# A change to a kernel

A Trainium2 kernel in raw Bass. Each change is traced through the code before it is run; then its result is given, and at the end why.

## The inputs

From the reference program:

~~~python
kernel_name = 'mk_vit_tower_cls_d1_tok_img768_r4_edfae6'
~~~

The reference program's inputs, by name, type and shape:

~~~text
x: float32 [16, 96, 96, 3]
cls_tok: float32 [1, 1, 192]
L0_tok_W: float32 [768, 192]
L0_tok_b: float32 [192]
L0_tok_pos_emb: float32 [36, 192]
L0_attn_w_attn: float32 [192, 576]
L0_attn_b_attn: float32 [576]
L0_attn_w_proj: float32 [192, 192]
L0_attn_b_proj: float32 [192]
L0_attn_w_mem: float32 [192, 384]
L0_attn_b_mem: float32 [384]
L0_attn_w_alpha: float32 [384, 192]
L0_attn_b_alpha: float32 [192]
L0_attn_memory_features: float32 [1, 100, 192]
L0_ffn_v_w: float32 [192]
L0_ffn_v_b: float32 []
L0_ffn_gate_w: float32 [192, 8]
L0_ffn_gate_b: float32 [8]
L0_ffn_w1: float32 [8, 192, 768]
L0_ffn_b1: float32 [8, 768]
L0_ffn_w2: float32 [8, 768, 192]
L0_ffn_b2: float32 [8, 192]
L0_ffn_out_w: float32 [2, 192]
L0_ffn_out_b: float32 [192]
L0_ffn_bk_scale: float32 [192]
~~~

## The kernel

This version passes the check below. Parts that the changes do not touch are left out, as marked.

~~~python
from contextlib import ExitStack
import concourse.bass as bass
from concourse import mybir
ALU = mybir.AluOpType
ACT = mybir.ActivationFunctionType
F32 = mybir.dt.float32
U32 = mybir.dt.uint32
I32 = mybir.dt.int32
BF16 = mybir.dt.bfloat16
AX_X = mybir.AxisListType.X
P = 128
# ... lines 12 to 38 stand in the diff
    FM = F // P
    U = B // 2
    with ExitStack() as ctx:
        def sb(name, shape, dt=F32):
            return ctx.enter_context(nc.sbuf_tensor(name, shape, dt))
        def sem(name):
            return ctx.enter_context(nc.semaphore(name))
        ps = ctx.enter_context(nc.psum_tensor("ps", [P, 8, 512], F32))
# ... lines 47 to 49 left out
        for name, width in CONSTS:
            named[name] = (at, at + width)
            at += width
        cst = sb("cst", [P, at])
        def const(name, rows=P):
            return cst[0:rows, named[name][0]:named[name][1]]
# ... lines 56 to 69 stand in the diff
        mv = sb("mv", [P, T, 2])
        eps = sb("eps", [P, T])
        half = sb("half", [P, T])
        rstd = sb("rstd", [P, T])
        xT = sb("xT", [P, 2, N])
        XR = B * 2 * S
        xrf = sb("xr", [P, 2 * XR + P])
        xr = xrf[:, 0:2 * XR].rearrange("p (m b r s) -> p m b r s", m=2, b=B, r=2)
        wsb = sb("wsb", [P, 16 * D + 2 * E + 2])
        wcol = [0]
        def weights(halves, n):
            c = wcol[0]
            wcol[0] += halves * n
            return wsb[:, c:c + halves * n].rearrange("p (a n) -> p a n", a=halves)
        wm = weights(2, 2 * D)
        wa = weights(2, 3 * D)
        wal = weights(4, D)
        wp = weights(2, D)
        gv = weights(2, E)
        vw = weights(2, 1)
        q = sb("q", [P, 2, N + 64])
        mid = sb("mid", [P, 2 * HH * N])
        kd = mid[:, :].rearrange("p (m j n) -> p m j n", m=2, j=HH)
        xg = mid[:, 0:NB * DS].rearrange("p (b n) -> p b n", b=NB)
        mf = sb("mf", [M, D])
        mT = sb("mT", [P, 2, M])
        mkd = sb("mkd", [P, 2, HH, M])
        mvz = sb("mvz", [P, NH, 32])
        NE_ = 4
        Eb = sb("Eb", [P, NE_, 512])
# ... lines 100 to 105 left out
        aT = sb("aT", [P, 2, N])
        a1T = sb("a1T", [P, 2, N])
        th = sb("th", [H, 2, 2, P])
        df = sb("df", [H, 2, 2, P])
        fT = sb("fT", [P, 2, N])
        lg = sb("lg", [P, T, E])
        m8 = sb("m8", [P, T, 8])
        i8 = sb("i8", [P, T, 8], U32)
# ... lines 114 to 118 left out
        ohs = sb("ohs", [P, T, E], BF16)
        trib = sb("trib", [P, P], BF16)
        oneb = sb("oneb", [P, P], BF16)
# ... lines 122 to 137 left out
        zero = sb("zero", [P, DS])
        comb = sb("comb", [P, 2, T, E])
        vrow = sb("vrow", [1, N])
        vrev = sb("vrev", [1, N])
        ar = sb("ar", [2 * B, S])
        asg = sb("asg", [2 * B, S])
        dre = sb("dre", [2 * B, S, 2])
        dsq = sb("dsq", [2 * B, 2])
        dn = sb("dn", [2 * B, 1])
        dri = sb("dri", [2 * B, 1])
        one32 = sb("one32", [2 * B, 1])
        bw = sb("bw", [B, S, 2])
        z = sb("z", [B, S, 2])
        zz = sb("zz", [B, S, 2])
        zn = sb("zn", [B, S])
        zr = sb("zr", [B, S])
        ft = sb("ft", [B, 2, S])
        R = E + 3
        feats = sb("feats", [R, N])
        ow = sb("ow", [R, D])
        bk = sb("bk", [R, D])
        W1 = early[:, 0:NW * 2 * F].rearrange("p (w a f) -> p w a f", w=NW, a=2)
        W2 = early[:, NW * 2 * F:NW * 2 * F + NW * FM * D].rearrange("p (w m n) -> p w m n", w=NW, m=FM)
        XT = sb("XT", [P, 2, 2, P])
# ... lines 162 to 168 stand in the diff
        xs_rows = xs_dram.rearrange("b p n -> (b p) n")
        sums = nc.dram_tensor("sums", [1 + N + P, D], F32).ap()
# ... lines 171 to 200 stand in the diff
        s_ag = sem("mean_and_variance")
        s_ve = sem("variance_plus_eps")
        s_rstd = sem("rstd_ready")
        s_xn = sem("tokens_normalised")
        s_xt = sem("tokens_transposed")
        s_xtc_a = sem("tokens_copied_by_act")
# ... lines 207 to 224 left out
        s_oc = {kind: sem(f"heads_copied_{kind}") for kind in ("self", "mem")}
# ... lines 226 to 248 left out
        s_w1 = [sem(f"hidden_weights_landed{i}") for i in range(NW)]
        s_w2 = [sem(f"output_weights_landed{i}") for i in range(NW)]
# ... lines 251 to 272 left out
        UNITS = []
# ... lines 274 to 279 left out
        for kind, _, _ in UNITS:
# ... lines 281 to 283 left out
        assert sum(1 for kind, _, _ in UNITS if kind == "mem") == 3 * T
# ... lines 285 to 289 left out
        LAST_UNIT = [max(i for i in range(NU) if UNITS[i][:1] + UNITS[i][1:2] == ("mem", t)
                         or i in SELF and 2 * S * UNITS[i][1] < P * t + ROWS[t]) for t in range(T)]
# ... lines 292 to 313 left out
        PAIRS = [-(-(P * t + ROWS[t]) // (2 * S)) for t in range(T)]
        def last_probs(i):
            return act_use["probs", i, 1 if UNITS[i][0] == "self" else 0]
        GROUPS = ((range(0, 3), slice(0, 3 * P)), (range(3, T), slice(3 * P, N)))
# ... lines 318 to 323 left out
        def repeated(m, a):
            b = slice(a * B // 2, (a + 1) * B // 2)
            return xr[:, m, b, :, :], xT[:, m, :].rearrange("p (b s) -> p b s", b=B)[:, b, None, :].broadcast_to([P, B // 2, 2, S])
        def unit_shape(i):
            kind, a, _ = UNITS[i]
            return (P, NH, S) if kind == "self" else (ROWS[a], 4, M)
# ... lines 330 to 336 stand in the diff
            m = ROWS[t]
            n = slice(P * t, P * t + m)
            eng.wait_ge(s_oc["self"], PAIRS[t])
            eng.wait_ge(s_oc["mem"], t + 1)
            eng.tensor_tensor(df[:, t % 2, :, 0:m], aT[0:H, :, n], a1T[0:H, :, n], ALU.subtract).then_inc(s_df, 1)
            eng.tensor_tensor(fT[0:H, :, n], aT[0:H, :, n], a1T[0:H, :, n], ALU.add).then_inc(s_df, 1)
        def blend(eng, t):
            m = ROWS[t]
            n = slice(P * t, P * t + m)
            eng.wait_ge(s_abr, act_use["blend", t] + 1)
            eng.wait_ge(s_df, 2 * t + 2)
            eng.tensor_tensor(df[:, t % 2, :, 0:m], th[:, t % 2, :, 0:m], df[:, t % 2, :, 0:m], ALU.mult).then_inc(s_fu, 1)
            eng.wait_ge(s_fu, t + 1)
# ... lines 350 to 379 stand in the diff
            sp.wait_ge(s_set, filled("bk"))
            sp.dma_start(bk[E:R, :], bk_scale.rearrange("(a n) -> a n", a=1).broadcast_to([3, D])).then_inc(s_ow, 16)
            def load_w1(b):
                w = b % NW
                e = nc.sync.value_load(ebi[0:1, b:b + 1], min_val=0, max_val=E - 1)
                if b >= NW:
                    sp.wait_ge(s_h1, 2 * (b - NW + 1))
                sp.dma_start(W1[0:H, w, :, :], w1[bass.DynSlice(e, 1)].rearrange("e (a p) f -> p (e a) f", p=H)).then_inc(s_w1[w], 16)
                sp.dma_start(W1[H:H + 1, w, 1, :], b1[bass.DynSlice(e, 1)]).then_inc(s_w1[w], 16)
            def load_w2(b):
                w = b % NW
                e = nc.sync.value_load(ebi[0:1, b:b + 1], min_val=0, max_val=E - 1)
                if b >= NW:
                    sp.wait_ge(s_y, b - NW + 1)
                sp.dma_start(W2[:, w, :, :], w2[bass.DynSlice(e, 1)].rearrange("e (m p) n -> p (e m) n", p=P)).then_inc(s_w2[w], 16)
            def load_tokens(b):
                r = nc.sync.value_load(row_i[0:1, b:b + 1], min_val=0, max_val=T * E)
                if b >= 4:
                    sp.wait_ge(s_xg[b % 4], 16 * (b // 4))
                sp.dma_start(xg[:, b, :], xs_dram[bass.DynSlice(r, 1)].rearrange("b p n -> p (b n)")).then_inc(s_xg[b % 4], 16)
            for t in range(T):
                sp.wait_ge(s_dbr, dve_use["proj", t] + 1)
                sp.dma_start(sums[1 + P * t:1 + P * t + ROWS[t], :], h[0:ROWS[t], t, :]).then_inc(s_res, 16)
            sp.wait_ge(s_eb, 1)
            sp.wait_ge(s_w1z, 1)
            load_w1(0)
            sp.wait_ge(s_brow, 1)
            sp.wait_ge(s_sct, 16 * 2 * T)
# ... lines 408 to 414 left out
            for b in range(3, NB):
# ... lines 416 to 418 left out
                if b == 12:
                    sp.wait_ge(s_side, 16 * len(SIDE))
                    sp.dma_start(acc[:, 0:T - 1, :], side[1:1 + P * (T - 1), :].rearrange("(t p) n -> p t n", p=P)).then_inc(s_sld, 16)
                    sp.dma_start(acc[0:ROWS[T - 1], T - 1, :], side[1 + P * (T - 1):1 + N, :]).then_inc(s_sld, 16)
            load_w2(NB - 1)
            sp.wait_ge(s_add, 16 * (NB - len(SIDE)))
            sp.wait_ge(s_acc, 32)
            sp.dma_start(out.rearrange("b s d -> (b s) d"), sums[1:1 + N, :]).then_inc(s_out, 16)
            sp.wait_ge(s_out, 16)
        @block.gpsimd
# ... lines 429 to 447 stand in the diff
            fill(q[:, :, N:N + 64], 0.0)
            fill(xrf[:, 2 * XR:2 * XR + P], 0.0)
            fill(Eb[:, :, 4 * M:], 0.0)
            fill(bk[:, :], 1.0)
            fill(one32[:, :], 1.0)
            fill(lg[:, :, :], 0.0)
            fill(m8[:, :, :], 0.0)
            fill(i8[:, :, :], 0)
            fill(ohs[:, :, :], 0.0)
# ... lines 457 to 462 stand in the diff
            for g, (tiles, _) in enumerate(GROUPS):
                rstd_of(tiles[0], tiles[-1] + 1, g)
            pool.wait_ge(s_rstd, len(GROUPS))
            for rows in (aT, a1T, fT, XT):
                fill(rows[H:P], 2.0 if rows is fT else 1.0)
            pool.wait_ge(s_set, filled("XT"))
            fill(feats[:, :], 1.0)
            fill(zero[:, :], 0.0)
            pool.wait_ge(s_set, filled("zero"))
            pool.dma_start(xs_rows.rearrange("(p b) n -> p b n", p=P), zero[:, None, :].broadcast_to([P, T * E + 1, DS])).then_inc(s_zs, 16)
            pool.dma_start(sums[1 + N:, :], zero[:, 0:D]).then_inc(s_dr, 16)
            pool.dma_start(side[1:1 + P * T, :].rearrange("(p t) n -> p t n", t=T), zero[:, None, 0:D].broadcast_to([P, T, D])).then_inc(s_dr, 16)
            pool.dma_start(side[1 + P * T:, :], zero[0:N + P - P * T, 0:D]).then_inc(s_dr, 16)
            pool.tensor_copy(xk[:, :, :, D], const("token")[:, None, :].broadcast_to([P, 2, T])).then_inc(s_id, 1)
# ... lines 477 to 479 left out
            def divide(i):
                m, nh, w = unit_shape(i)
                pool.wait_ge(s_ri, i + 1)
                e = unit_tile(Eb[:, i % NE_, :], i)
                pool.tensor_tensor(e, e, rs[0:m, i % NE_, 0:nh, None].broadcast_to([m, nh, w]), ALU.mult).then_inc(s_pr, 1)
            def scatter(t, k):
# ... lines 486 to 490 left out
                pool.indirect_dma_start(out=xs_rows, out_offset=bass.IndirectOffsetOnAxis(ap=sli[0:ROWS[t], t, k:k + 1], axis=0),
                                        in_=xk[0:ROWS[t], k, t, :], in_offset=None).then_inc(s_sct, 16)
# ... lines 493 to 508 left out
            for r, v in enumerate((vrow, vrev)):
                pool.dma_start(ar[B * r:B * r + B, :], v[:, :].rearrange("p (b s) -> p b s", b=B)).then_inc(s_ar, 16)
            def added(b):
                return len([a for a in range(b) if (a in SIDE) == (b in SIDE)])
            def add_blocks(b0, b1_):
                for b in range(b0, b1_):
# ... lines 515 to 519 left out
                    pool.indirect_dma_start(out=to, out_offset=bass.IndirectOffsetOnAxis(ap=slot_row[:, b:b + 1], axis=0),
                                            in_=ysb[:, b % 3, :], in_offset=None, compute_op=ALU.add).then_inc(s_to, 16)
# ... lines 522 to 525 left out
            pool.dma_start(bw[:, :, :], dre[B:2 * B, :, :]).then_inc(s_bwd, 16)
            pool.wait_ge(s_z, 1)
            for r in range(2):
                pool.dma_start(feats[E + r:E + r + 1, :].rearrange("p (b s) -> p b s", b=B), ft[:, r, :]).then_inc(s_fe, 16)
            add_blocks(9, 12)
            pool.wait_ge(s_ba, T)
            pool.wait_ge(s_add, 16 * added(12))
            pool.dma_start(sums[1:1 + P * (T - 1), :].rearrange("(t p) n -> p t n", p=P), acc[:, 0:T - 1, :], accum_op=ALU.add).then_inc(s_acc, 16)
            pool.dma_start(sums[1 + P * (T - 1):1 + N, :], acc[0:ROWS[T - 1], T - 1, :], accum_op=ALU.add).then_inc(s_acc, 16)
            pool.wait_ge(s_acc, 32)
# ... lines 536 to 547 stand in the diff
                act.activation(xT[0:H, 1, n], group_bank(g, 1), ACT.Copy).then_inc(s_xtc_a, 1)
            act.wait_ge(s_mt, 1)
            act.wait_ge(s_set, filled("mT"))
            act.activation(mT[0:H, :, :], ps[0:H, 0, 0:256].rearrange("p (a m) -> p a m", a=2)[:, :, 0:M], ACT.Copy).then_inc(s_mtc, 1)
            for a in range(2):
                n = token_half(a)
                act.wait_ge(s_k, 2 * a + 1)
                for j in range(HH):
                    act.activation(kd[:, 0, j, n], ps[:, QK_BANK[a][0], 0:N2], ACT.Copy, scale=headmask[:, j:j + 1]).then_inc(s_kc_a, 1)
                for m in range(2):
                    act.wait_ge(s_q, 2 * a + m + 1)
                    act.activation(q[:, m, n], ps[:, QK_BANK[a][2 + m], 0:N2], ACT.Copy).then_inc(s_qc, 1)
                act.wait_ge(s_xtc_v, a + 1)
                act.activation(*repeated(0, a), ACT.Copy).then_inc(s_xr_a, 1)
                if a == 0:
                    act.wait_ge(s_mkv, 1)
                    for j in range(HH):
                        act.activation(mkd[:, :, j, :], ps[:, 2, 0:256].rearrange("p (a m) -> p a m", a=2)[:, :, 0:M], ACT.Copy,
                                       scale=headmask[:, j:j + 1]).then_inc(s_mkc, 1)
            def exps(i):
                act.wait_ge(s_dbr, dve_use["scores", i] + 1)
                e = unit_tile(Eb[:, i % NE_, :], i)
                act.activation(e, e, ACT.Exp).then_inc(s_exp, 1)
            def copy_probs(i):
                kind, a, g = UNITS[i]
                for r in range(2 if kind == "self" else 1):
# ... lines 574 to 579 left out
                    if kind == "self":
                        act.activation(PTs[:, k % NPT, 0:3 * P], bank[:, 0:3 * P], ACT.Copy).then_inc(s_abr, 1)
                    else:
                        m = ROWS[a]
                        act.activation(PTs[:, k % NPT, :].rearrange("p (c m) -> p c m", c=4)[:, :, 0:m],
                                       bank.rearrange("p (c m) -> p c m", c=4)[:, :, 0:m], ACT.Copy).then_inc(s_abr, 1)
            def halves_bank(u, m):
                return ps[0:H, ACT_BANK[u % 3], 0:2 * P].rearrange("p (a m) -> p a m", a=2)[:, :, 0:m]
            def copy_heads(i):
                kind, a, g = UNITS[i]
                o = ps[0:H, O_BANK, O_COL[kind]:O_COL[kind] + 256].rearrange("p (a m) -> p a m", a=2)
                if kind == "self":
                    w = 2 * S
                    act.wait_ge(s_o, i + 1)
                    act.activation(aT[0:H, :, w * a:w * a + w], o[:, :, 0:w], ACT.Copy).then_inc(s_oc[kind], 1)
                elif g == 2:
                    m = ROWS[a]
                    act.wait_ge(s_o, i + 1)
                    act.activation(a1T[0:H, :, P * a:P * a + m], o[:, :, 0:m], ACT.Copy).then_inc(s_oc[kind], 1)
            def tanh(t):
# ... lines 600 to 603 left out
                act.activation(th[:, t % 2, :, 0:ROWS[t]], halves_bank(u, ROWS[t]), ACT.Tanh, scale=0.5).then_inc(s_abr, 1)
            def copy_tokens(t):
                m = ROWS[t]
                u = act_use["turn", t]
                act.wait_ge(s_abf, u + 1)
                act.activation(xT[0:H, :, P * t:P * t + m], halves_bank(u, m), ACT.Copy).then_inc(s_abr, 1)
                act.activation(xk[0:m, 1, t, 0:D], xk[0:m, 0, t, 0:D], ACT.Copy)
# ... lines 611 to 629 left out
            for b in range(NB):
                act.wait_ge(s_bt, b + 1)
                act.wait_ge(s_set, filled("XT"))
                act.activation(XT[0:H, b % 2, :, :], ps[0:H, 6 + b % 2, 0:256].rearrange("p (a m) -> p a m", a=2), ACT.Copy).then_inc(s_btc, 1)
# ... lines 634 to 638 left out
                                   ACT.Gelu_apprx_tanh).then_inc(s_ge, 1)
        @block.vector
        def _(dve):
            dve.memset(wsb[H:P, :], 0.0).then_inc(s_wz, 1)
            step = {s_sv: 0, s_lgz: 0, s_tk: 0}
            def link(ins, s=s_sv):
# ... lines 645 to 659 stand in the diff
                dve.wait_ge(s_st, T * n + t + 1)
                dve.bn_aggr(mv[0:m, t, :], st6[0:m, t, :]).then_inc(s_ag, 1)
            def normalise_group(g):
                dve.wait_ge(s_rstd, g + 1)
                for t in GROUPS[g][0]:
                    m = ROWS[t]
# ... lines 666 to 674 stand in the diff
                    normalise_group(0)
            def copy_group(g):
                tiles, n = GROUPS[g]
                dve.wait_ge(s_xt, tiles[-1] + 1)
                dve.tensor_copy(xT[0:H, 0, n], group_bank(g, 0)).then_inc(s_xtc_v, 1)
            dve.wait_ge(s_set, filled("xT"))
# ... lines 681 to 683 left out
            for a in range(2):
# ... lines 685 to 690 left out
                if a == 0:
                    dve.wait_ge(s_mkv, 2)
                    dve.wait_ge(s_set, filled("mvz"))
                    mvv = ps[0:M, 0, 0:D].rearrange("p (j a d) -> p j a d", a=2, d=DH)
                    for a in range(2):
                        dve.tensor_copy(mvz[0:M, a::2, DH * a:DH * a + DH], mvv[:, :, a, :]).then_inc(s_mvc, 1)
# ... lines 697 to 701 left out
            def shift(i):
# ... lines 703 to 707 left out
                dve.tensor_tensor(unit_tile(Eb[:, i % NE_, :], i), unit_tile(ps[:, DVE_BANK[u % 3], :], i),
                                  mx[0:m, i % NE_, 0:nh, None].broadcast_to([m, nh, w]), ALU.subtract).then_inc(s_dbr, 1)
            def sums(i):
                m, nh, w = unit_shape(i)
                dve.wait_ge(s_exp, i + 1)
                dve.tensor_reduce(sm[0:m, i % NE_, 0:nh], unit_tile(Eb[:, i % NE_, :], i), AX_X, ALU.add).then_inc(s_sum, 1)
# ... lines 714 to 717 left out
            def mask_values(i):
# ... lines 719 to 722 left out
                dve.tensor_tensor(vbd[:, u % 2, :, :], ps[:, V_BANK, 0:2 * D].rearrange("p (a n) -> p a n", a=2),
                                  vmask[:, None, :].broadcast_to([P, 2, D]), ALU.mult).then_inc(s_vc, 1)
            def project(t):
# ... lines 726 to 728 left out
                dve.scalar_tensor_tensor(out=h[0:m, t, :], in0=ps[0:m, DVE_BANK[u % 3], 0:D], scalar=0.5, in1=h[0:m, t, :],
                                         op0=ALU.mult, op1=ALU.add).then_inc(s_dbr, 1)
                dve.wait_ge(s_dbr, u + 1)
                moments(1, t)
            def normalise(t):
                m = ROWS[t]
                dve.wait_ge(s_rstd, len(GROUPS) + t + 1)
                dve.tensor_scalar(xk[0:m, 0, t, 0:D], h[0:m, t, :], mv[0:m, t, 0:1], rstd[0:m, t:t + 1], ALU.subtract, ALU.mult).then_inc(s_xn, 1)
            def choose(t):
# ... lines 738 to 740 left out
                dve.tensor_copy(lg[0:m, t, :], ps[0:m, DVE_BANK[u % 3], 0:E]).then_inc(s_dbr, 1)
# ... lines 742 to 744 left out
                dve.tensor_tensor(g1[:, t:t + 1], m8[:, t, 1:2], m8[:, t, 0:1], ALU.subtract).then_inc(s_g1, 1)
# ... lines 746 to 748 left out
                dve.tensor_tensor(ohs[:, t, :], oh[:, 0, t, :], oh[:, 1, t, :], ALU.add).then_inc(s_oh, 1)
            def place(t):
# ... lines 751 to 765 left out
                dve.tensor_tensor(xk[:, 1, t, D + 1:D + 2], g2[:, t:t + 1], xk[:, 0, t, D + 1:D + 2], ALU.mult).then_inc(s_xk, 1)
            dve.tensor_copy(trib[:, :], const("before"))
            dve.wait_ge(s_set, len(FILLS))
# ... lines 769 to 797 left out
            route(dve.tensor_tensor(cmp8[:, :, :], nblk[:, None, :].broadcast_to([P, E, E]), const("through").rearrange("p (a e) -> p a e", a=E), ALU.mult))
# ... lines 799 to 809 left out
            dve.tensor_copy(vrev[:, :].rearrange("p (b s) -> p b s", b=B), vrow[:, :].rearrange("p (b s) -> p b s", b=B)[:, :, ::-1]).then_inc(s_vrc, 1)
            for k in range(2):
                route(dve.tensor_tensor(comb[:, k, :, :], oh[:, k, :, :], xk[:, k, :, D + 1:D + 2].broadcast_to([P, T, E]), ALU.mult))
            dve.tensor_tensor(comb[:, 0, :, :], comb[:, 0, :, :], comb[:, 1, :, :], ALU.add).then_inc(s_cb, 1)
            def copy_block(b):
                if b % 4 == 0:
# ... lines 816 to 820 left out
                    dve.tensor_tensor(slot_row[:, n], xg[:, n, D], slot_dummy[:, n], ALU.add).then_inc(s_row, 1)
# ... lines 822 to 827 left out
            dve.wait_ge(s_set, filled("feats"))
            dve.tensor_copy(feats[0:E, :], psf[0:E, 4 * 512:4 * 512 + N]).then_inc(s_ctc, 1)
            dve.wait_ge(s_ar, 32)
            link(dve.tensor_scalar(ar[:, :], ar[:, :], -2.0, None, ALU.add))
            link(dve.tensor_tensor(asg[:, :], ar[:, :], const("alternate", 2 * B), ALU.mult))
            dve.tensor_copy(dre[:, 0, 1:2], one32[:, :])
            link(dve.tensor_copy(dre[:, 0, 0:1], asg[:, 0:1]))
            for n in range(1, S):
# ... lines 836 to 838 left out
                link(dve.tensor_reduce(dn[:, :], dsq[:, :], AX_X, ALU.add))
                link(dve.reciprocal(dri[:, :], dn[:, :]))
                dve.tensor_scalar(dre[:, n, 0:1], dre[:, n - 1, 0:1], dri[:, 0:1], asg[:, n:n + 1], ALU.mult, ALU.add)
                link(dve.tensor_scalar(dre[:, n, 1:2], dre[:, n - 1, 1:2], dri[:, 0:1], 1.0, ALU.mult, ALU.add))
            dve.tensor_tensor(dre[:, :, 0], dre[:, :, 0], const("alternate", 2 * B), ALU.mult).then_inc(s_sn, 1)
            dve.wait_ge(s_bwd, 16)
            rev = bw[:, ::-1, :]
            link(dve.tensor_tensor(z[:, :, :], dre[0:B, :, :], rev, ALU.add))
            link(dve.tensor_tensor(z[:, :, 0], z[:, :, 0], ar[0:B, :], ALU.subtract))
            link(dve.tensor_scalar(z[:, :, 1], z[:, :, 1], -1.0, None, ALU.add))
            link(dve.tensor_tensor(zz[:, :, :], z[:, :, :], z[:, :, :], ALU.mult))
            link(dve.tensor_reduce(zn[:, :], zz[:, :, :], AX_X, ALU.add))
            link(dve.reciprocal(zr[:, :], zn[:, :]))
            link(dve.tensor_tensor(ft[:, :, :], z[:, :, :].rearrange("p s c -> p c s"), zr[:, None, :].broadcast_to([B, 2, S]), ALU.mult))
            dve.tensor_scalar(ft[:, :, :], ft[:, :, :], -10.0, 10.0, ALU.max, ALU.min).then_inc(s_z, 1)
            dve.wait_ge(s_ow, 64)
            dve.tensor_tensor(ow[:, :], ow[:, :], bk[:, :], ALU.mult).then_inc(s_owb, 1)
            for b in range(9, NB):
                if b == 12:
                    for t in range(T):
                        m = ROWS[t]
                        dve.wait_ge(s_sp, t + 1)
                        dve.wait_ge(s_sld, 32)
                        dve.tensor_tensor(acc[0:m, t, :], ps[0:m, 6 + t % 2, 256:256 + D], acc[0:m, t, :], ALU.add).then_inc(s_ba, 1)
                copy_block(b)
        @block.tensor
        def _(pe):
# ... lines 866 to 899 stand in the diff
                for m in range(2):
                    o = ps[:, 2, 128 * m:128 * m + M]
                    pe.matmul(o, wm[:, 0, H * m:H * m + P], mT[:, 0, :], start=True, stop=False)
                    ins = pe.matmul(o, wm[:, 1, H * m:H * m + P], mT[:, 1, :], start=False, stop=True)
                ins.then_inc(s_mkv, 1)
                pe.matmul(ps[0:M, 0, 0:D], mT[:, 0, :], wm[:, 0, D:2 * D], start=True, stop=False)
                pe.matmul(ps[0:M, 0, 0:D], mT[:, 1, :], wm[:, 1, D:2 * D], start=False, stop=True).then_inc(s_mkv, 1)
            for g, (tiles, _) in enumerate(GROUPS):
                for t in tiles:
                    m = ROWS[t]
                    c = P * (t - tiles[0])
                    pe.wait_ge(s_xn, t + 1)
# ... lines 912 to 918 stand in the diff
            ins.then_inc(s_mt, 1)
            pe.wait_ge(s_wat, 32)
            pe.wait_ge(s_h, T)
            for a in range(2):
                if a == 1:
                    memory_products()
                pe.wait_ge(s_xtc_a, a + 1)
                pe.wait_ge(s_xtc_v, a + 1)
                for b, col in enumerate((D, D + H, 0, H)):
# ... lines 928 to 931 left out
                    pe.matmul(o, wa[:, 0, col:col + P], xT[:, 0, token_half(a)], start=True, stop=False)
                    pe.matmul(o, wa[:, 1, col:col + P], xT[:, 1, token_half(a)], start=False, stop=True).then_inc(s_k if b < 2 else s_q, 1)
# ... lines 934 to 946 left out
            def scores(i):
                kind, a, g = UNITS[i]
                s = dve_bank(dve_use["scores", i])
                if kind == "self":
                    for r in range(2):
                        n0 = (2 * a + r) * S
                        for m in range(2):
                            ins = pe.matmul(s[64 * r:64 * r + 64, HH * S * m:HH * S * (m + 1)], q[:, m, n0:n0 + 64],
                                            kd[:, m, :, n0:n0 + S], start=True, stop=True)
                else:
                    rows = ROWS[a]
                    for m, h0, h1, c0_ in (((0, 0, 4, 0),), ((0, 4, 6, 0), (1, 0, 2, 2 * M)), ((1, 2, 6, 0),))[g]:
                        ins = pe.matmul(s[0:rows, c0_:c0_ + (h1 - h0) * M], q[:, m, P * a:P * a + rows], mkd[:, m, h0:h1, :],
                                        start=True, stop=True)
                ins.then_inc(s_dbf, 1)
            def values(i):
# ... lines 963 to 965 left out
                for r in range(2):
                    o = ps[:, V_BANK, D * r:D * (r + 1)]
                    c = (2 * u + r) * 2 * S
                    pe.matmul(o, xrf[:, c:c + P], wa[:, 0, 2 * D:3 * D], start=True, stop=False)
                    ins = pe.matmul(o, xrf[:, XR + c:XR + c + P], wa[:, 1, 2 * D:3 * D], start=False, stop=True)
                ins.then_inc(s_v, 1)
            def transposes(i):
                kind, a, g = UNITS[i]
                e = Eb[:, i % NE_, :]
                pe.wait_ge(s_pr, i + 1)
                for r in range(2 if kind == "self" else 1):
                    o = act_bank(act_use["probs", i, r])
                    if kind == "self":
                        for c in range(3):
                            h0 = 2 * (3 * r + c) * S
                            ins = pe.transpose(o[:, P * c:P * c + P], e[:, h0:h0 + P], ident)
                    else:
                        m = ROWS[a]
                        for c in range(4):
                            ins = pe.transpose(o[:, P * c:P * c + m], e[0:m, c * M:c * M + P], ident[0:m, 0:m])
                    ins.then_inc(s_abf, 1)
            def heads(i):
                kind, a, g = UNITS[i]
                o = ps[:, O_BANK, O_COL[kind]:O_COL[kind] + 256]
# ... lines 990 to 993 left out
                if kind == "self":
                    pe.wait_ge(s_abr, last_probs(i) + 1)
                    pe.wait_ge(s_vc, a + 1)
                    for c in range(6):
                        pt = PTs[:, (PT0[i] + c // 3) % NPT, P * (c % 3):P * (c % 3) + P]
                        for r in range(2):
                            c0_ = (c // 3) * P + r * S
                            ins = pe.matmul(o[32 * (c % 3):32 * (c % 3) + 32, c0_:c0_ + S], vbd[:, a % 2, r, 32 * c:32 * c + 32],
                                            pt[:, 64 * r:64 * r + S], start=True, stop=True)
                else:
                    pe.wait_ge(s_abr, last_probs(i) + 1)
                    m = ROWS[a]
                    pt = PTs[:, PT0[i] % NPT, :]
                    for c in range(4):
                        j = 2 * g + c // 2
                        ins = pe.matmul(o[32 * (j % 3):32 * (j % 3) + 32, (j // 3) * P:(j // 3) * P + m], mvz[:, 4 * g + c, :],
                                        pt[:, P * c:P * c + m], start=(c % 2 == 0), stop=(c % 2 == 1))
                ins.then_inc(s_o, 1)
            def blend(t):
# ... lines 1013 to 1019 stand in the diff
                    c = slice(H * a, H * a + H)
                    z = o[0:H, P * a:P * a + m]
                    for k, (w, x_) in enumerate(((0, aT[:, 0, n]), (1, aT[:, 1, n]), (2, a1T[:, 0, n]), (3, a1T[:, 1, n]))):
                        ins = pe.matmul(z, wal[:, w, c], x_, start=(k == 0), stop=(k == 3))
                ins.then_inc(s_abf, 1)
            def project_tile(t):
                m = ROWS[t]
# ... lines 1027 to 1029 left out
                pe.matmul(o, fT[:, 0, n], wp[:, 0, :], start=True, stop=False)
                pe.matmul(o, fT[:, 1, n], wp[:, 1, :], start=False, stop=True).then_inc(s_dbf, 1)
            def turn(t):
                m = ROWS[t]
                o = act_bank(act_use["turn", t])
                pe.wait_ge(s_xn, T + t + 1)
                pe.transpose(o[0:H, 0:m], xk[0:m, 0, t, 0:H], ident[0:m, 0:m])
                pe.transpose(o[0:H, P:P + m], xk[0:m, 0, t, H:D], ident[0:m, 0:m]).then_inc(s_abf, 1)
            def gate(t):
# ... lines 1039 to 1045 stand in the diff
            def rank(t):
                o = dve_bank(dve_use["rank", t])
                pe.wait_ge(s_oh, t + 1)
                ins = pe.matmul(o[:, 0:E], trib[:, :], ohs[:, t, :], start=True, stop=(t == 0))
                for r in range(t):
                    ins = pe.matmul(o[:, 0:E], oneb[:, :], ohs[:, r, :], start=False, stop=(r == t - 1))
                if t == T - 1:
                    for r in range(T):
                        ins = pe.matmul(o[:, E:2 * E], oneb[:, :], ohs[:, r, :], start=(r == 0), stop=(r == T - 1))
# ... lines 1055 to 1077 left out
            for a in range(2):
                n = slice(a * N2, (a + 1) * N2)
                pe.matmul(ps[0:1, 4 + a, 0:N2], vw[:, 0, :], xT[:, 0, n], start=True, stop=False)
                ins = pe.matmul(ps[0:1, 4 + a, 0:N2], vw[:, 1, :], xT[:, 1, n], start=False, stop=True)
            ins.then_inc(s_vr, 1)
            pe.wait_ge(s_abr, len(act_use))
            for _ in range(4):
                pe.matmul(ps[:, 2, 0:3 * P], ident, cst[:, 0:3 * P], start=True, stop=True)
# ... lines 1086 to 1092 left out
            def spread(b):
# ... lines 1094 to 1096 left out
                for m in range(2):
                    ins = pe.transpose(ps[0:H, 6 + b % 2, P * m:P * m + P], xg[:, b, H * m:H * m + H], ident)
                ins.then_inc(s_bt, 1)
            def hidden(b):
                w = b % NW
                pe.wait_ge(s_w1[w], 32 * (b // NW + 1))
# ... lines 1103 to 1105 left out
                for f in range(FM):
                    o = ps[:, 2 * (b % 2) + f // 3, P * (f % 3):P * (f % 3) + P]
                    pe.matmul(o, W1[:, w, 0, P * f:P * f + P], XT[:, b % 2, 0, :], start=True, stop=False)
                    ins = pe.matmul(o, W1[:, w, 1, P * f:P * f + P], XT[:, b % 2, 1, :], start=False, stop=True)
                    if f % 3 == 2:
                        ins.then_inc(s_h1, 1)
            def outputs(b):
                w = b % NW
                if b >= 2:
                    pe.wait_ge(s_yc, b - 1)
                pe.wait_ge(s_w2[w], 16 * (b // NW + 1))
                o = ps[:, 4 + b % 2, 0:D]
                for f in range(FM):
                    if f % 3 == 0:
                        pe.wait_ge(s_ge, 2 * b + f // 3 + 1)
                    ins = pe.matmul(o, hT[:, b % 2, f, :], W2[:, w, f, :], start=(f == 0), stop=(f == FM - 1))
                ins.then_inc(s_y, 1)
            spread(0)
            for b in range(NB):
# ... lines 1125 to 1133 left out
                if b == 12:
                    pe.wait_ge(s_owb, 1)
                    pe.wait_ge(s_fe, 32)
                    for t in range(T):
                        m = ROWS[t]
                        if t >= 2:
                            pe.wait_ge(s_ba, t - 1)
                        pe.wait_ge(s_btc, 14)
# ... lines 1142 to 1151 stand in the diff
    from concourse import mybir as _mybir
# ... lines 1153 to 1164 stand in the diff
        "ident": p == _np.arange(128),
        "headmask": p // 16 == _np.arange(6),
        "vmask": p // 37 == (_np.arange(192) // 16) % 2,
        "iota": e + 0 * p,
        "blocks_from": 128 * _np.arange(5) + 0 * p,
        "through": (e[None, :] <= e[:, None]).reshape(1, 64) + 0 * p,
        "block": _np.arange(17) + 0 * p,
        "no_token": 100 * (128 * _np.arange(5) + p >= 592),
        "before": p < _np.arange(128),
        "region": 640 * e + 0 * p,
        "token": 128 * _np.arange(5) + p + 1,
        "dummy": 593 + p,
# ... lines 1177 to 1184 stand in the diff
    return r.results[0]["out_0"]
~~~

## The check

Each version is built for the chip and then run in the instruction-level simulator with its race detector on. The run must end, and the outputs must be finite and agree with the reference within bounds. A version can fail by a data race, a semaphore race, a deadlock, NaN or inf, wrong values, a read of memory that it has not written, or a refusal by the build. The simulator fills memory that was never written with NaN and refuses most reads of bytes that still belong to an earlier tile.

## Change 1, to the kernel above

~~~diff
--- before.py
+++ after.py
@@ -12,27 +12,18 @@
 CONSTS = (("ident", 128), ("headmask", 6), ("vmask", 192), ("iota", 8), ("blocks_from", 5), ("through", 64),
           ("block", 17), ("no_token", 5), ("before", 128), ("alternate", 37),
           ("region", 8), ("token", 5), ("dummy", 1))
-def vit_block(nc, x, cls_tok, tok_w, tok_b, pos_emb, w_attn, b_attn, w_proj, b_proj, w_mem, b_mem, w_alpha, b_alpha,
-              memory, v_w, v_b, gate_w, gate_b, w1, b1, w2, b2, out_w, out_b, bk_scale, consts, out):
-    B, IMG, _, CH = x.shape
-    PDIM, D = tok_w.shape
-    GRID = 6
-    PATCH = IMG // GRID
-    NP_ = GRID * GRID
-    S = NP_ + 1
+def vit_block(nc, patches, places, weights_in, biases_in, memory, w1, b1, w2, b2, out_w, out_b, bk_scale, consts, out):
+    B, S, D = out.shape
     N = B * S
+    CK = patches.shape[0]
     N2 = N // 2
     NH, DH = 12, 16
-    M = memory.shape[1]
+    M = memory.shape[0]
     E, _, F = w1.shape
     H = D // 2
     HH = NH // 2
     T = -(-N // P)
     ROWS = [min(P, N - P * t) for t in range(T)]
-    ROW = CH * PATCH
-    IH = 2
-    CK = PDIM // P
-    GW = GRID
     NB = (2 * N - E) // P + E
     DS = D + 2
     NW = 3
@@ -56,14 +47,9 @@
         ident = const("ident")
         headmask = const("headmask")
         vmask = const("vmask")
-        early = sb("early", [P, 2 * PATCH * IMG * CH])
-        xs = early[0:B * GRID, 0:PATCH * IMG * CH].rearrange("p (i j) -> p i j", i=PATCH)
-        xp = early[0:B * GRID, PATCH * IMG * CH:].rearrange("p (g i j) -> p g i j", g=GW, i=PATCH)
-        wt = sb("wt", [P, CK, D])
-        pT = sb("pT", [P, CK, B, S])
-        sel = sb("sel", [S, B, S])
-        pc = sb("pc", [S, D])
-        bb = sb("bb", [S, D])
+        early = sb("early", [P, NW * 2 * F + NW * FM * D])
+        pT = sb("pT", [P, CK, N + D])
+        sel = sb("sel", [S + 1, N + D])
         h = sb("h", [P, T, D])
         xn = sb("xn", [P, T, D])
         st6 = sb("st6", [P, T, 6])
@@ -162,7 +148,7 @@
         hT = sb("hT", [P, 2, FM, P])
         ysb = sb("ysb", [P, 3, D])
         acc = sb("acc", [P, T, D])
-        xk = pT[:, :, :, :].rearrange("p c b s -> p (c b s)")[:, 0:2 * T * DS].rearrange("p (k t n) -> p k t n", k=2, t=T)
+        xk = pT[:, :, :].rearrange("p c n -> p (c n)")[:, 0:2 * T * DS].rearrange("p (k t n) -> p k t n", k=2, t=T)
         slot_dummy = sb("slot_dummy", [P, NB])
         slot_row = sb("slot_row", [P, NB], U32)
         xs_dram = nc.dram_tensor("slots_in", [T * E + 1, P, DS], F32).ap()
@@ -171,30 +157,22 @@
         side = nc.dram_tensor("side", [1 + N + P, D], F32).ap()
         SIDE = range(1, 9, 2)
         s_cst = sem("consts_landed")
-        s_x = [sem(f"image_rows_landed{i}") for i in range(IH)]
-        s_wt = sem("patch_weights_landed")
+        s_x = [sem(f"patches_landed{i}") for i in range(CK)]
         s_pos = sem("positions_landed")
         s_mem = sem("memory_landed")
         s_wat = sem("attn_weights_landed")
         s_wal = sem("alpha_weights_landed")
-        s_gw = sem("gate_weights_landed")
         s_ow = sem("spec_weights_landed")
         s_set = sem("pool_setup")
         s_wz = sem("weight_rows_cleared")
         s_w1z = sem("expert_weight_rows_cleared")
-        s_sel = sem("selector_ready")
-        s_pc = sem("positions_ready")
         s_mt = sem("memory_transposed")
         s_mtc = sem("memory_transposed_copied")
         s_mkv = sem("memory_kv_ready")
         s_mkc = sem("memory_keys_spread")
         s_mvc = sem("memory_values_spread")
-        s_xp = sem("patch_rows_gathered")
         s_xr_a = sem("tokens_repeated_by_act")
         s_xr_v = sem("tokens_repeated_by_dve")
-        s_pt = sem("patches_transposed")
-        s_ptc_a = sem("patches_copied_by_act")
-        s_ptc_v = sem("patches_copied_by_dve")
         s_tok = sem("tokens_summed")
         s_h = sem("tokens_copied")
         s_st = sem("moments_taken")
@@ -330,7 +308,7 @@
         def unit_tile(buf, i):
             m, nh, w = unit_shape(i)
             return buf[0:m, 0:nh * w].rearrange("p (h w) -> p h w", h=nh)
-        FILLS = "bb pT mv eps half mT xT mvz q xrf Eb bk one32 lg m8 i8 ohs oneb aT a1T fT XT feats zero".split()
+        FILLS = "mv eps half mT xT mvz q xrf Eb bk one32 lg m8 i8 ohs oneb aT a1T fT XT feats zero".split()
         def filled(name):
             return FILLS.index(name) + 1
         def half_blend(eng, t):
@@ -350,30 +328,19 @@
             eng.tensor_tensor(fT[0:H, :, n], fT[0:H, :, n], df[:, t % 2, :, 0:m], ALU.add).then_inc(s_ft, 1)
         @block.sync
         def _(sp):
-            xv = x.rearrange("b (g i) j c -> (b g) i (j c)", i=PATCH)
             sp.dma_start(cst[:, :], consts).then_inc(s_cst, 16)
-            for ih in range(IH):
-                sp.dma_start(xs[:, 8 * ih:8 * ih + 8, :], xv[:, 8 * ih:8 * ih + 8, :]).then_inc(s_x[ih], 16)
-            sp.dma_start(wt[:, :, :], tok_w.rearrange("(c p) n -> p c n", p=P)).then_inc(s_wt, 16)
-            def halves(dst, src, s):
-                sp.dma_start(dst, src.rearrange("(a p) n -> p a n", p=H)).then_inc(s, 16)
+            sp.dma_start(sel[:, :], places).then_inc(s_pos, 16)
+            for c in range(CK):
+                sp.dma_start(pT[:, c, :], patches[c]).then_inc(s_x[c], 16)
             def row(dst, src, s):
                 sp.dma_start(dst, src.rearrange("(a n) -> a n", a=1)).then_inc(s, 16)
-            halves(wa[0:H, :, :], w_attn, s_wat)
-            sp.dma_start(mf[:, :], memory[0]).then_inc(s_mem, 16)
-            halves(wm[0:H, :, :], w_mem, s_mem)
+            first = 10 * D
+            sp.dma_start(mf[:, :], memory).then_inc(s_mem, 16)
+            sp.dma_start(wsb[0:H, 0:first], weights_in[:, 0:first]).then_inc(s_wat, 16)
             sp.wait_ge(s_wz, 1)
-            row(wa[H:H + 1, 1, :], b_attn, s_wat)
-            row(wm[H:H + 1, 1, :], b_mem, s_mem)
-            halves(wal[0:H, :, :], w_alpha, s_wal)
-            row(wal[H:H + 1, 3, :], b_alpha, s_wal)
-            halves(wp[0:H, :, :], w_proj, s_wal)
-            row(wp[H:H + 1, 1, :], b_proj, s_wal)
-            halves(gv[0:H, :, :], gate_w, s_gw)
-            row(gv[H:H + 1, 1, :], gate_b, s_gw)
-            for m in range(2):
-                sp.dma_start(vw[0:H, m, :], v_w.rearrange("(p a) -> p a", a=1)[H * m:H * m + H]).then_inc(s_gw, 16)
-            sp.dma_start(vw[H:H + 1, 1, :], v_b).then_inc(s_gw, 16)
+            sp.dma_start(wsb[H:H + 1, 0:first], biases_in[:, 0:first]).then_inc(s_wat, 16)
+            sp.dma_start(wsb[0:H, first:], weights_in[:, first:]).then_inc(s_wal, 16)
+            sp.dma_start(wsb[H:H + 1, first:], biases_in[:, first:]).then_inc(s_wal, 16)
             sp.dma_start(ow[0:E, :], b2).then_inc(s_ow, 16)
             sp.dma_start(ow[E:E + 2, :], out_w).then_inc(s_ow, 16)
             row(ow[E + 2:E + 3, :], out_b, s_ow)
@@ -429,19 +396,9 @@
         def _(pool):
             def fill(dst, value):
                 pool.memset(dst, value).then_inc(s_set, 1)
-            pool.dma_start(pc[0:1, :], cls_tok[0]).then_inc(s_pos, 16)
-            pool.dma_start(pc[1:S, :], pos_emb).then_inc(s_pos, 16)
-            pool.dma_start(bb[1:S, :], tok_b.rearrange("(a n) -> a n", a=1).broadcast_to([NP_, D])).then_inc(s_pos, 16)
-            fill(bb[0:1, :], 0.0)
-            fill(pT[:, :, :, 0:1], 0.0)
-            pool.wait_ge(s_cst, 16)
-            pool.tensor_copy(sel[:, :, :], ident[0:S, None, 0:S].broadcast_to([S, B, S])).then_inc(s_sel, 1)
             fill(mv[:, :, :], 1.0)
             fill(eps[:, :], 1e-5)
             fill(half[:, :], -0.5)
-            pool.wait_ge(s_pos, 48)
-            pool.wait_ge(s_set, filled("bb"))
-            pool.tensor_tensor(pc[:, :], pc[:, :], bb[:, :], ALU.add).then_inc(s_pc, 1)
             fill(mT[:, :, :], 1.0)
             fill(xT[:, :, :], 1.0)
             fill(mvz[:, :, :], 0.0)
@@ -457,6 +414,7 @@
             fill(oneb[:, :], 1.0)
             def rstd_of(t0, t1, n):
                 pool.wait_ge(s_ag, t1 if n < len(GROUPS) else T + t1)
+                pool.wait_ge(s_set, filled("half"))
                 pool.tensor_tensor(rstd[:, t0:t1], mv[:, t0:t1, 1], eps[:, t0:t1], ALU.add).then_inc(s_ve, 1)
                 pool.wait_ge(s_ve, n + 1)
                 pool.tensor_tensor(rstd[:, t0:t1], rstd[:, t0:t1], half[:, t0:t1], ALU.pow).then_inc(s_rstd, 1)
@@ -536,12 +494,9 @@
             add_blocks(12, NB)
         @block.scalar
         def _(act):
-            for n in range(1, 2 * CK, 2):
-                act.wait_ge(s_pt, n + 1)
-                c, g = n // 2, n % 2
-                act.activation(pT[:, c, :, 1:S].rearrange("p b (gh gw) -> p gw b gh", gw=GRID)[:, 3 * g:3 * g + 3],
-                               ps[:, n % 4, 0:3 * B * GRID].rearrange("p (gw b gh) -> p gw b gh", gw=3, b=B),
-                               ACT.Copy).then_inc(s_ptc_a, 1)
+            for t in range(T):
+                act.wait_ge(s_tok, t + 1)
+                act.activation(h[0:ROWS[t], t, :], ps[0:ROWS[t], 3 + t, 0:D], ACT.Copy).then_inc(s_h, 1)
             act.wait_ge(s_set, filled("xT"))
             for g, (tiles, n) in enumerate(GROUPS):
                 act.wait_ge(s_xt, tiles[-1] + 1)
@@ -645,15 +600,6 @@
                 step[s] += 1
                 ins.then_inc(s, 1)
                 dve.wait_ge(s, step[s])
-            for ih in range(IH):
-                dve.wait_ge(s_x[ih], 16)
-                dve.tensor_copy(xp[:, :, 8 * ih:8 * ih + 8, :], xs[:, 8 * ih:8 * ih + 8, :].rearrange("p i (g j) -> p g i j", g=GW)).then_inc(s_xp, 1)
-            dve.wait_ge(s_set, filled("pT"))
-            for n in range(0, 2 * CK, 2):
-                dve.wait_ge(s_pt, n + 1)
-                c, g = n // 2, n % 2
-                dve.tensor_copy(pT[:, c, :, 1:S].rearrange("p b (gh gw) -> p gw b gh", gw=GRID)[:, 3 * g:3 * g + 3],
-                                ps[:, n % 4, 0:3 * B * GRID].rearrange("p (gw b gh) -> p gw b gh", gw=3, b=B)).then_inc(s_ptc_v, 1)
             def moments(n, t):
                 m = ROWS[t]
                 dve.bn_stats(st6[0:m, t, :], h[0:m, t, :]).then_inc(s_st, 1)
@@ -666,9 +612,6 @@
                     dve.tensor_scalar(xn[0:m, t, :], h[0:m, t, :], mv[0:m, t, 0:1], rstd[0:m, t:t + 1], ALU.subtract, ALU.mult).then_inc(s_xn, 1)
             dve.wait_ge(s_set, filled("mv"))
             for t in range(T):
-                m = ROWS[t]
-                dve.wait_ge(s_tok, t + 1)
-                dve.tensor_copy(h[0:m, t, :], ps[0:m, 4 + t % 4, 0:D]).then_inc(s_h, 1)
                 dve.wait_ge(s_h, t + 1)
                 moments(0, t)
                 if t == 3:
@@ -866,34 +809,17 @@
             pe.wait_ge(s_cst, 16)
             for _ in range(4):
                 pe.matmul(ps[:, 7, 0:3 * P], ident, cst[:, 0:3 * P], start=True, stop=True)
-            for n in range(2 * CK):
-                c, g = n // 2, n % 2
-                if n >= 4:
-                    if n % 2:
-                        pe.wait_ge(s_ptc_a, (n - 4) // 2 + 1)
-                    else:
-                        pe.wait_ge(s_ptc_v, (n - 4) // 2 + 1)
-                pe.wait_ge(s_xp, c // (CK // IH) + 1)
-                for a in range(3):
-                    patch = xp[:, 3 * g + a, :, :].rearrange("p i j -> p (i j)")
-                    ins = pe.transpose(ps[:, n % 4, a * 96:a * 96 + 96], patch[:, P * c:P * c + P], ident[0:96, 0:96])
-                ins.then_inc(s_pt, 1)
-            pe.wait_ge(s_sel, 1)
-            pe.wait_ge(s_pc, 1)
-            pe.wait_ge(s_wt, 16)
-            pe.wait_ge(s_ptc_a, CK)
-            pe.wait_ge(s_ptc_v, CK)
-            self_ = sel[:, :, :].rearrange("p b s -> p (b s)")
+            pe.wait_ge(s_pos, 16)
             for t in range(T):
                 m = ROWS[t]
-                if t >= 4:
-                    pe.wait_ge(s_h, t - 3)
-                o = ps[0:m, 4 + t % 4, 0:D]
-                pe.matmul(o, self_[:, P * t:P * t + m], pc[:, :], start=True, stop=False)
-                for c in range(CK):
-                    ins = pe.matmul(o, pT[:, c, :, :].rearrange("p b s -> p (b s)")[:, P * t:P * t + m], wt[:, c, :],
-                                    start=False, stop=(c == CK - 1))
-                ins.then_inc(s_tok, 1)
+                pe.matmul(ps[0:m, 3 + t, 0:D], sel[:, P * t:P * t + m], sel[:, N:N + D], start=True, stop=False)
+            for c in range(CK):
+                pe.wait_ge(s_x[c], 16)
+                for t in range(T):
+                    m = ROWS[t]
+                    ins = pe.matmul(ps[0:m, 3 + t, 0:D], pT[:, c, P * t:P * t + m], pT[:, c, N:N + D], start=False, stop=(c == CK - 1))
+                    if c == CK - 1:
+                        ins.then_inc(s_tok, 1)
             def memory_products():
                 pe.wait_ge(s_mtc, 1)
                 pe.wait_ge(s_xtc_a, 1)
@@ -912,7 +838,7 @@
                     for a in range(2):
                         ins = pe.transpose(group_bank(g, a)[:, c:c + m], xn[0:m, t, H * a:H * a + H], ident[0:m, 0:m])
                     ins.then_inc(s_xt, 1)
-            pe.wait_ge(s_mem, 48)
+            pe.wait_ge(s_mem, 16)
             pe.wait_ge(s_xtc_v, 1)
             for m in range(2):
                 ins = pe.transpose(ps[0:H, 0, 128 * m:128 * m + M], mf[:, H * m:H * m + H], ident[0:M, 0:M])
@@ -1013,7 +939,7 @@
                 m = ROWS[t]
                 n = slice(P * t, P * t + m)
                 o = act_bank(act_use["blend", t])
-                pe.wait_ge(s_wal, 64)
+                pe.wait_ge(s_wal, 32)
                 pe.wait_ge(s_oc["self"], PAIRS[t])
                 pe.wait_ge(s_oc["mem"], t + 1)
                 for a in range(2):
@@ -1039,7 +965,6 @@
                 m = ROWS[t]
                 n = slice(P * t, P * t + m)
                 o = dve_bank(dve_use["gate", t])[0:m, 0:E]
-                pe.wait_ge(s_gw, 80)
                 pe.wait_ge(s_abr, act_use["turn", t] + 1)
                 pe.matmul(o, xT[:, 0, n], gv[:, 0, :], start=True, stop=False)
                 pe.matmul(o, xT[:, 1, n], gv[:, 1, :], start=False, stop=True).then_inc(s_dbf, 1)
@@ -1142,10 +1067,6 @@
                         pe.matmul(ps[0:m, 6 + t % 2, 256:256 + D], feats[:, P * t:P * t + m], ow[:, :], start=True, stop=True).then_inc(s_sp, 1)
                     pe.wait_ge(s_ba, T)
             outputs(NB - 1)
-_INS = ["x", "cls_tok", "L0_tok_W", "L0_tok_b", "L0_tok_pos_emb", "L0_attn_w_attn", "L0_attn_b_attn", "L0_attn_w_proj",
-        "L0_attn_b_proj", "L0_attn_w_mem", "L0_attn_b_mem", "L0_attn_w_alpha", "L0_attn_b_alpha", "L0_attn_memory_features",
-        "L0_ffn_v_w", "L0_ffn_v_b", "L0_ffn_gate_w", "L0_ffn_gate_b", "L0_ffn_w1", "L0_ffn_b1", "L0_ffn_w2", "L0_ffn_b2",
-        "L0_ffn_out_w", "L0_ffn_out_b", "L0_ffn_bk_scale"]
 def kernel(**inputs):
     import numpy as _np
     import concourse.bacc as _bacc
@@ -1153,12 +1074,33 @@
     from concourse.bass_utils import run_bass_kernel_spmd as _run
     nc = _bacc.Bacc("TRN2", target_bir_lowering=False, num_devices=1)
     arrays, args = {}, []
-    for name in _INS:
-        a = _np.ascontiguousarray(inputs[name])
-        if a.ndim == 0:
-            a = a.reshape(1, 1)
+    given = {name: _np.asarray(a, dtype=_np.float32) for name, a in inputs.items()}
+    def give(name, a):
+        a = _np.ascontiguousarray(a)
         arrays[f"in_{name}"] = a
         args.append(nc.dram_tensor(f"in_{name}", a.shape, _mybir.dt.from_np(a.dtype), kind="ExternalInput").ap())
+    tokens, width = 16 * 37, 192
+    x = given["x"].reshape(16, 6, 16, 6, 16, 3).transpose(2, 4, 5, 0, 1, 3).reshape(768, 16, 36)
+    x = _np.concatenate([_np.zeros((768, 16, 1), _np.float32), x], axis=2).reshape(6, 128, tokens)
+    give("patches", _np.concatenate([x, given["L0_tok_W"].reshape(6, 128, width)], axis=2))
+    s = _np.arange(tokens)[None, :] % 37
+    row = _np.arange(38)[:, None]
+    where = _np.where(row < 36, s == row + 1, _np.where(row == 36, s == 0, s > 0)).astype(_np.float32)
+    rows = _np.concatenate([given["L0_tok_pos_emb"], given["cls_tok"][0], given["L0_tok_b"][None, :]], axis=0)
+    give("places", _np.concatenate([where, rows], axis=1))
+    def halves(name, n):
+        w = given[name].reshape(-1, 96, n)
+        return w.transpose(1, 0, 2).reshape(96, -1)
+    def last_half(name, halves_, n):
+        return _np.concatenate([_np.zeros((1, (halves_ - 1) * n), _np.float32), given[name].reshape(1, n)], axis=1)
+    give("weights", _np.concatenate([halves("L0_attn_w_mem", 384), halves("L0_attn_w_attn", 576), halves("L0_attn_w_alpha", 192),
+                                     halves("L0_attn_w_proj", 192), halves("L0_ffn_gate_w", 8), halves("L0_ffn_v_w", 1)], axis=1))
+    give("biases", _np.concatenate([last_half("L0_attn_b_mem", 2, 384), last_half("L0_attn_b_attn", 2, 576),
+                                    last_half("L0_attn_b_alpha", 4, 192), last_half("L0_attn_b_proj", 2, 192),
+                                    last_half("L0_ffn_gate_b", 2, 8), last_half("L0_ffn_v_b", 2, 1)], axis=1))
+    give("memory", given["L0_attn_memory_features"][0])
+    for name in ("w1", "b1", "w2", "b2", "out_w", "out_b", "bk_scale"):
+        give(name, given[f"L0_ffn_{name}"])
     p = _np.arange(128)[:, None]
     e = _np.arange(8)
     tables = {
@@ -1177,8 +1119,7 @@
         "alternate": 1 - 2 * (_np.arange(37) % 2) + 0 * p,
     }
     consts = _np.concatenate([tables[name] for name, _ in CONSTS], axis=1).astype(_np.float32)
-    arrays["in_consts"] = consts
-    args.append(nc.dram_tensor("in_consts", consts.shape, _mybir.dt.float32, kind="ExternalInput").ap())
+    give("consts", consts)
     args.append(nc.dram_tensor("out_0", (16, 37, 192), _mybir.dt.float32, kind="ExternalOutput").ap())
     vit_block(nc, *args)
     r = _run(nc, [arrays], core_ids=[0])
~~~

### Trace

1. The hunks in order.
   - Signature: takes host-packed `patches`, `places`, `weights_in`, `biases_in`; shapes come from `out`, `patches`, `memory`.
   - SBUF: `early` shrinks; `xs`, `xp`, `wt`, `pc`, `bb` go; `pT` becomes [P, CK, N+D], `sel` [S+1, N+D].
   - `xk` alias is rebuilt over the new `pT`.
   - Semaphores: image, selector, patch and gate ones and `s_pc` go; `s_x` becomes one per chunk.
   - `FILLS` loses `bb` and `pT`.
   - Sync: one load for `sel`, six for `pT`, four for `wsb`.
   - Pool: loses `pc`, `bb`, `sel` work and the `s_cst` wait; gains a wait on `filled("half")`.
   - Scalar: copies tokens from banks 3+t to `h`, raising `s_h`.
   - Vector: loses patch gathers and the `h` copy.
   - Tensor: new token loop; `s_mem` 48 to 16, `s_wal` 64 to 32, `s_gw` wait dropped.
   - Host: packs the arrays.

2. Shapes. `out` is (16, 37, 192), so N = 592, T = 5, ROWS = 128 four times and 80, H = 96, CK = 6. `hidden` raises `s_h1` at f%3 == 2 and the loads wait for two per block, so FM = 6 and F = 768. `early` is 3·1536 + 3·6·192 = 8064 words against 9216 before, exactly W1 plus W2. `pT` grows 3552 to 4704 words and `sel` 592 to 784; `wt` (1152), `pc` and `bb` (192 each) go. The net change is -1344 words per partition, so space shrinks.

3. Host tokens. The image reshapes to (b, gh, i, gw, j, c) and transposes to (i, j, c, b, gh, gw). The feature index is i·48 + j·3 + c, which is what the old `xp` gave. The token index gh·6 + gw matches the old `(gh gw)`, with a zero column at s = 0. The weight chunk is reshape(6, 128, 192), the old `(c p)`. In `places`, rows 0 to 35 pick s == row+1, row 36 picks s == 0, row 37 picks s > 0, beside pos_emb, cls and tok_b. The sum equals the old class-token, position and bias term.

4. Host weights. Column order must follow `weights(...)`: wm 4D, wa 6D, wal 4D, wp 2D, gv 2E, vw 2. The concatenation is 768 + 1152 + 768 + 384 + 16 + 2 = 3090 = 16D + 2E + 2. Biases go to the last half of each group, zeros elsewhere in row 96. That row's earlier halves were zero by the memset; same values. The order of `give` calls matches the parameters, `consts` and `out` last.

5. Does the memset of `wsb[H:P]` race with loads? Loads of rows 0:96 are disjoint. Both row-96 loads follow `sp.wait_ge(s_wz, 1)`. Closed.

6. Weight waits. `s_wat` gets 32 from the two loads of columns 0:1920, which hold wm and wa. PE waits `s_wat` 32 before the loop that calls `memory_products()`, so `wm` is covered though `s_mem` now only covers `mf` with its one load of 16. `s_wal` gets 32; `blend` waits 32. Gate and value weights lost their wait: are they read earlier? `gate(t)` waits for the turn copy of tile t, which needs the second normalisation of t, its projection, and `fT` blended from `blend(t)` on PE. That blend waited `s_wal` 32, so `gv` and `vw` have landed before gate and the later value matmuls.

7. Fill counts. The list now has 22 names: mv, eps, half, mT, xT, mvz, q, xrf, Eb, bk, one32, lg, m8, i8, ohs, oneb, four row fills, feats, zero. The issue order in the pool body is the same, so `filled(name)` values agree: half = 3, xT = 5, zero = 22. The new wait for 3 orders the eps and half reads after their fills, and these are issued earlier, so it cannot block.

8. The removed `pool.wait_ge(s_cst, 16)`: does pool read `const("token")` unordered? The first pool pass waits `s_ag`, raised after `s_st`, after `s_h`, after `s_tok`, whose matmuls follow PE's `s_cst` wait. The later token copy comes after that. Scalar and Vector constant reads follow `s_tok` or `s_h` as well. Ordered.

9. `xk` over `pT`: 2·5·194 = 1940 words, so chunks 0 to 2. The first overwrite is the token copy after `s_rstd` 2, which needs `s_ag` 5, hence `s_h` 5, hence `s_tok` 5. That increment is on the final matmul (c = 5, t = 4). The Trainium skill states that MATMULs complete in program order, so every `pT` read is done.

10. Token loop. t = 0: `sel[:, 0:128]` with K = 38 into bank 3, start True. t = 4: 80 columns into bank 7. Then c = 0: wait `s_x[0]` 16, five accumulating matmuls; c = 3 the same; c = 5 raises `s_tok` 1 to 5. Interleaved groups can lose bits by a second start in one bank, but each group has its own bank 3 to 7 and one start. Bank 7 held the warm-up matmuls, same engine in order and overwritten by the start. `sel` is guarded by `s_pos` 16, its whole single load.

11. Scalar reads bank 3+t after `s_tok` t+1 while PE writes the next banks only. No bank is shared in that window. Each of the five copies is [m, 192] fp32 from PSUM to SBUF, legal on that engine. Vector waits `s_h` t+1 before `bn_stats`. No cycle: Scalar waits PE, PE waits only loads, and the `mv` fill comes before pool's `s_ag` wait.

12. Next PSUM users: group 0 transposes wait `s_xn`, which Vector issues at t == 3 after `s_h` 4. Bank 7 may then still be under the fifth Scalar copy. Does `group_bank(0, a)` touch bank 7? Its definition is left out. The memory transposes into bank 0 wait `s_xtc_v` 1, and `memory_products`, which writes banks 2 and 0, waits `s_xtc_a` 1; that agrees with group banks in the low half. Group 1 needs `s_xn` 4, issued after the loop and so after `s_h` 5. The query and key matmuls wait `s_h` T. Nothing printed shows a conflict.

13. Expert weights: W1 and W2 no longer share bytes with image rows. Their loads still wait `s_w1z` and `s_eb`, and rows 96 up were never covered by `xs`, whose rows were 0:96, so no initialisation was lost.

14. Nothing traced fails. The riskiest new access is the overwrite of `pT` by `xk`, closed by `pool.wait_ge(s_rstd, len(GROUPS))`; the remaining doubt is the unprinted group banks against bank 7. The forecast is a pass.

Verdict before the run: it passes the check (chance of passing: 84 in 100).

### Result

The version passed the check. It also gave the right result on a Trainium2 chip.

## Why change 1 passed

A near version failed with a data race:

~~~text
RaceCondition: Single-core race (core 0)
READ(eps) without proper synchronization with prior op WRITE(eps) which is Pool instruction #6, but this READ is only synchronized with Pool instructions through #5.
Prior Instruction I-935 :  PL Memset out=[dt.float32@eps_set:[[5, 128], [1, 5]]] mode=Const constant=925353388  update:S[pool_setup]++1
Current Instruction I-951 :  PL TensorTensor wait:S[mean_and_variance]>=3 out=[dt.float32@rstd_set:[[5, 128], [1, 3]]] in=[dt.float32@mv_set+1:[[10, 128], [2, 3]], dt.float32@eps_set:[[5, 128], [1, 3]]] op=AluOpType.add  update:S[variance_plus_eps]++1
~~~

From that version to this one:

~~~diff
--- before.py
+++ after.py
@@ -415,4 +415,5 @@
             def rstd_of(t0, t1, n):
                 pool.wait_ge(s_ag, t1 if n < len(GROUPS) else T + t1)
+                pool.wait_ge(s_set, filled("half"))
                 pool.tensor_tensor(rstd[:, t0:t1], mv[:, t0:t1, 1], eps[:, t0:t1], ALU.add).then_inc(s_ve, 1)
                 pool.wait_ge(s_ve, n + 1)
~~~

The rule comes from the message: the checker counts a Pool read as safe after a Pool write only if a wait reaches the Pool write or an explicit drain stands between them. Issue order alone does not count.

The weak place is the first add in `rstd_of`, which reads `eps`. In the near version it waited only on `s_ag` >= 3. That chain reaches Pool work through `dve.wait_ge(s_set, filled("mv"))`, which is fill 1. The message says the read is synchronized through #5 while the `eps` memset is #6; #5 is likely the `mv` fill directly before it.

Before the change, `pool.tensor_tensor(pc[:, :], pc[:, :], bb[:, :], ALU.add).then_inc(s_pc, 1)` stood after the `eps` and `half` fills. PE waited on `s_pc`, and `s_tok`, `s_h`, `s_st` and `s_ag` carried that back to Pool. The change removes the add and that wait.

The added `pool.wait_ge(s_set, filled("half"))` waits for 3, so `mv`, `eps` and `half` are all covered, the later `ALU.pow` read of `half` included. It stands after those fills on the same queue, so it cannot block. The near version on the chip: not run.

The trace in hindsight. Step 7 decided it: it counted `half` as fill 3 and closed the `eps` and `half` reads with the added wait. It did not say that the removed `s_pc` chain had covered them before, and step 14 ranked the `xk` overwrite as riskier. 

Step 12 rests on the left-out definition of `group_bank` and infers low banks from two waits. The simulator pass settles bank 7 against the fifth Scalar copy for the checker, and the correct chip run agrees.

To carry over. When a change deletes a Pool instruction that signals another engine, check which earlier Pool fills were ordered only through that signal, and whether each later Pool read still waits for its fill.
